# A change to a kernel

A Trainium2 kernel in Tile for eight cores. Each change is traced through the code before it is run; then its result is given, and at the end why.

## The inputs

From the reference program:

~~~python
kernel_name = 'mk_flamingo_gated_d1_seqx_r4_635fb9'
~~~

The reference program's inputs, by name, type and shape, before any split over the cores:

~~~text
x: bfloat16 [32, 128, 512]
ctx_512: bfloat16 [32, 128, 128]
g_xattn: bfloat16 [1]
g_ffn: bfloat16 [1]
L0_xattn_Wq: bfloat16 [2048, 512]
L0_xattn_w_kc_q: bfloat16 [16, 128, 384]
L0_xattn_w_kc_kv: bfloat16 [16, 128, 128]
L0_xattn_W_qr: bfloat16 [16, 384, 64]
L0_xattn_W_kr: bfloat16 [16, 128, 64]
L0_xattn_Wo: bfloat16 [512, 2048]
L0_ffn_router: bfloat16 [512, 8]
L0_ffn_w_up_gate: bfloat16 [8, 512, 704]
L0_ffn_w_down: bfloat16 [8, 352, 512]
L0_ffn_shared_w_up_gate: bfloat16 [512, 2816]
L0_ffn_shared_w_down: bfloat16 [1408, 512]
~~~

## The kernel

This version passes the check below.

~~~python
import numpy as np
import ml_dtypes
import concourse.bass as bass
from concourse import mybir
from concourse.kernels.custom_comms.mesh import tile_mesh_allgather_device
from concourse.libnrt import PhysicalAddress, get_dma_mask_from_physical, logical_to_physical_core_id
F32 = mybir.dt.float32
F16 = mybir.dt.float16
BF16 = mybir.dt.bfloat16
I32 = mybir.dt.int32
U32 = mybir.dt.uint32
ACT = mybir.ActivationFunctionType
ALU = mybir.AluOpType
AX = mybir.AxisListType
GROUPS = [list(range(8))]
NSTAT = 8
NOVF = 7
NBLK = NSTAT + NOVF
CAP = 1280.0
EPS = 1e-5
def input_shard_spec():
    all8 = ("core_a", "core_b", "hbm")
    return {
        "x": (all8, None, None),
        "ctx_512": (all8, None, None),
        "L0_xattn_Wq": (all8, None),
        "L0_xattn_w_kc_q": (all8, None, None),
        "L0_xattn_W_qr": (all8, None, None),
        "L0_xattn_w_kc_kv": (all8, None, None),
        "L0_xattn_Wo": (None, all8),
    }
def _tables():
    inv = 1.0 / 10000.0 ** (np.arange(0, 128, 2, dtype=np.float32) / 128)
    fr = np.arange(128, dtype=np.float32)[:, None] * inv[None]
    sin = np.repeat(np.sin(fr), 2, -1).astype(np.float32)
    cos = np.repeat(np.cos(fr), 2, -1).astype(np.float32)
    sinr = np.concatenate([-sin[:, :64], sin[:, 64:]], -1)
    ident = np.eye(128, dtype=np.float32)
    upper = (np.arange(128)[:, None] < np.arange(128)[None]).astype(np.float32)
    iota8 = np.tile(np.arange(8, dtype=np.float32)[None], (128, 1))
    iota16 = np.tile(np.arange(16, dtype=np.float32)[None], (128, 1))
    stat = np.tile(128.0 * np.arange(8, dtype=np.float32)[None], (128, 1))
    f32 = np.concatenate([cos, sinr, iota8, iota16, stat, 896.0 - stat], 1).astype(np.float32)
    ones = np.ones((128, 128), np.float32)
    f16 = np.concatenate([ident, upper, ones], 1).astype(np.float16)
    mask = np.zeros((8, 16, 8, 8), np.float32)
    for r in range(8):
        mask[r, :, :r, :] = 1.0
    return f32, f16, ident.astype(ml_dtypes.bfloat16), mask.reshape(8, -1)
def _root_route(arm):
    rank = arm.logical % 8
    root = logical_to_physical_core_id(arm.logical - rank, arm.node_id_4, trn_type="TRN2")
    pa = PhysicalAddress.from_phys(root, node_id=arm.node_id_4)
    legal = get_dma_mask_from_physical(arm.pa.phys, root)
    picked = [e for e in range(16) if legal >> e & 1][:8]
    assert len(picked) == 8
    return rank, {"pid": pa.pnc, "routing_id": pa.rid, "dma_engine_mask": sum(1 << e for e in picked)}
def kernel(tc, ins, outs):
    nc = tc.nc
    out = outs[0]
    f32np, f16np, idbf_np, mask_np = _tables()
    c32_d = nc.inline_tensor(f32np, name="c32tab")
    c16_d = nc.inline_tensor(f16np, name="c16tab")
    idb_d = nc.inline_tensor(idbf_np, name="idbtab")
    msk_d = nc.inline_tensor(mask_np, name="msktab")
    def act_copy(o, i):
        return nc.scalar.activation(o, i, ACT.Copy)
    def dve_copy(o, i):
        return nc.vector.tensor_copy(o, i)
    def after(later, earlier):
        tc.add_manual_dep(later.ins, earlier.ins.name, mybir.DependencyInfo(mybir.DependencyClass.Sync, mybir.DependencyReason.DATA), reason="bulk load behind the exchanges")
    with (
        tc.tile_pool(name="per", bufs=1) as per,
        tc.tile_pool(name="wst", bufs=5) as wst,
        tc.tile_pool(name="dr", bufs=1, space=bass.MemoryType.DRAM) as dr,
        tc.psum_pool(name="ps", bufs=1) as psp,
    ):
        nbuf = {"sc": 4, "cx": 2, "tp": 1, "po": 1}
        def ps(shape, dt=F32, tag="sc"):
            return psp.tile(shape, dt, name=f"ps_{tag}", tag=tag, bufs=nbuf[tag])
        pre_cm = tc.tile_pool(name="att", bufs=1)
        att = pre_cm.__enter__()
        at2_cm = tc.tile_pool(name="at2", bufs=2)
        at2 = at2_cm.__enter__()
        pre_cm2 = tc.tile_pool(name="pre", bufs=1)
        pre = pre_cm2.__enter__()
        wkq = pre.tile([128, 2, 384], BF16, name="wkq")
        nc.sync.dma_start(out=wkq[:], in_=ins["L0_xattn_w_kc_q"].rearrange("h k q -> k h q"))
        idb = per.tile([128, 128], BF16, name="idb")
        nc.scalar.dma_start(out=idb[:], in_=idb_d[:, :])
        wqr = pre.tile([128, 2, 3, 64], BF16, name="wqr")
        nc.sync.dma_start(out=wqr[:], in_=ins["L0_xattn_W_qr"].rearrange("h (j q) r -> q h j r", q=128))
        wq = pre.tile([128, 2, 512], BF16, name="wq")
        nc.scalar.dma_start(out=wq[:], in_=ins["L0_xattn_Wq"].rearrange("(h k) d -> k h d", k=128))
        c32 = per.tile([128, 296], F32, name="c32")
        nc.scalar.dma_start(out=c32[:], in_=c32_d[:, :])
        cx = pre.tile([128, 4, 128], BF16, name="cx")
        nc.sync.dma_start(out=cx[:], in_=ins["ctx_512"].rearrange("t p d -> p t d"))
        c16 = per.tile([128, 384], F16, name="c16")
        nc.scalar.dma_start(out=c16[:], in_=c16_d[:, :])
        id16 = c16[:, 0:128]
        upper = c16[:, 128:256]
        ones = c16[:, 256:384]
        cosT = c32[:, 0:128]
        sinT = c32[:, 128:256]
        iota8 = c32[:, 256:264]
        iota16 = c32[:, 264:280]
        stat8 = c32[:, 280:288]
        ovf8 = c32[:, 288:296]
        xb = per.tile([128, 4, 512], BF16, name="xb")
        for t in range(0, 4, 2):
            nc.sync.dma_start(out=xb[:, t:t + 2], in_=ins["x"][t:t + 2].rearrange("t p d -> p t d"))
        wkr = pre.tile([128, 16, 64], BF16, name="wkr")
        nc.scalar.dma_start(out=wkr[:], in_=ins["L0_xattn_W_kr"].rearrange("h d r -> d h r"))
        gsc = per.tile([128, 2], BF16, name="gsc")
        nc.scalar.dma_start(out=gsc[:, 0:1], in_=ins["g_xattn"][:].partition_broadcast(128))
        nc.scalar.dma_start(out=gsc[:, 1:2], in_=ins["g_ffn"][:].partition_broadcast(128))
        wo = pre.tile([128, 4, 256], BF16, name="wo")
        wkv = pre.tile([128, 2, 128], BF16, name="wkv")
        rtr = per.tile([128, 4, 8], BF16, name="rtr")
        msk = per.tile([16, 64], F32, name="msk")
        pid = nc.sync.partition_id()
        mh = per.tile([128, 4], F32, name="mh")
        nc.gpsimd.memset(mh[:], -0.5)
        zt = per.tile([128, 512], F16, name="zt")
        nc.gpsimd.memset(zt[:], 0.0)
        one8 = per.tile([128, 8], F32, name="one8")
        nc.gpsimd.memset(one8[:], 1.0)
        xg = dr.tile([NBLK * 128, 512], F16, name="xg")
        og = dr.tile([NBLK * 128, 512], F16, name="og")
        x1 = per.tile([128, 4, 512], F32, name="x1")
        xn2 = per.tile([128, 4, 512], F16, name="xn2")
        xn2T = per.tile([128, 4, 512], F16, name="xn2T")
        wsu = per.tile([128, 4, 2816], BF16, name="wsu")
        wsd = per.tile([128, 11, 512], BF16, name="wsd")
        th = per.tile([128, 2], F32, name="th")
        def ln_stats(src, st, t):
            nc.vector.bn_stats(st[:, t, 0:6], src)
            nc.vector.bn_aggr(st[:, t, 6:8], st[:, t, 0:6])
        def rstd_of(st, t0, t1):
            nc.vector.tensor_scalar_add(st[:, t0:t1, 8:9], st[:, t0:t1, 7:8], EPS)
            nc.gpsimd.tensor_tensor(st[:, t0:t1, 9:10], st[:, t0:t1, 8:9], mh[:, t0:t1].unsqueeze(2), ALU.pow)
        order_cm = tc.manual_schedule(engines={mybir.EngineType.PE, mybir.EngineType.Activation, mybir.EngineType.DVE, mybir.EngineType.Pool})
        order_cm.__enter__()
        warm = per.tile([128, 8], F32, name="warm")
        nc.scalar.activation(warm[:], one8[:], ACT.Exp)
        kvr = att.tile([128, 4, 128], F16, name="kvr")
        ta = pre.tile([128, 4, 128], F32, name="ta")
        tb = pre.tile([128, 4, 128], F32, name="tb")
        nc.gpsimd.tensor_tensor(ta[:], cx[:], cosT.unsqueeze(1).to_broadcast([128, 4, 128]), ALU.mult)
        wkT = pre.tile([128, 6, 128], BF16, name="wkT")
        pt = ps([128, 6, 128], BF16)
        for h in range(2):
            for j in range(3):
                nc.tensor.transpose(pt[:, h * 3 + j, :], wkq[:, h, j * 128:(j + 1) * 128], idb[:])
        dve_copy(wkT[:], pt[:])
        pp = ps([128, 2, 64])
        for h in range(2):
            for j in range(3):
                nc.tensor.matmul(pp[:, h, :], wkT[:, h * 3 + j, :], wqr[:, h, j, :], start=(j == 0), stop=(j == 2))
        ph = pre.tile([128, 2, 64], F16, name="ph")
        dve_copy(ph[:], pp[:])
        pw = ps([128, 4, 2, 64])
        for c in range(4):
            for h in range(2):
                nc.tensor.matmul(pw[:, c, h, :], wq[:, h, c * 128:(c + 1) * 128], ph[:, h, :], start=True, stop=True)
        wf_m = pre.tile([128, 512], F16, name="wf_m")
        act_copy(wf_m[:], pw[:].rearrange("p c h r -> p (c h r)"))
        wf = pre.tile([128, 8, 512], F16, name="wf")
        tile_mesh_allgather_device(tc, wf[:], wf_m[:], "R p f -> S p R f", replica_groups=GROUPS)
        st1 = pre.tile([128, 4, 10], F32, name="st1")
        xn = pre.tile([128, 4, 512], F16, name="xn")
        xnT = pre.tile([128, 4, 512], F16, name="xnT")
        nc.vector.tensor_tensor(tb[:, :, 0:64], cx[:, :, 64:128], sinT[:, 0:64].unsqueeze(1).to_broadcast([128, 4, 64]), ALU.mult)
        nc.vector.tensor_tensor(tb[:, :, 64:128], cx[:, :, 0:64], sinT[:, 64:128].unsqueeze(1).to_broadcast([128, 4, 64]), ALU.mult)
        ln_stats(xb[:, 0, :], st1, 0)
        nc.vector.tensor_tensor(kvr[:], ta[:], tb[:], ALU.add)
        ln_stats(xb[:, 1, :], st1, 1)
        rstd_of(st1, 0, 2)
        kvT = pre.tile([128, 512], F16, name="kvT")
        pt = ps([128, 512], F16, "tp")
        for b in range(4):
            nc.tensor.transpose(pt[:, b * 128:(b + 1) * 128], kvr[:, b, :], id16)
        gate = dve_copy(kvT[:], pt[:])
        after(nc.sync.dma_start(out=wo[:], in_=ins["L0_xattn_Wo"].rearrange("(c p) k -> p c k", p=128)), gate)
        after(nc.sync.dma_start(out=wkv[:], in_=ins["L0_xattn_w_kc_kv"].rearrange("h k d -> k h d")), gate)
        krT = att.tile([128, 8, 512], F16, name="krT")
        qrT = att.tile([128, 8, 512], F16, name="qrT")
        ln_stats(xb[:, 2, :], st1, 2)
        ln_stats(xb[:, 3, :], st1, 3)
        rstd_of(st1, 2, 4)
        nc.scalar.activation(th[:], gsc[:], ACT.Tanh)
        for p in range(8):
            pk = ps([128, 512], F32, "cx" if p % 3 == 2 else "sc")
            nc.tensor.matmul(pk[:], wkr[:, 2 * p:2 * p + 2, :].rearrange("d h r -> d (h r)"), kvT[:], start=True, stop=True)
            act_copy(krT[:, p, :], pk[:])
        for t in range(4):
            nc.vector.tensor_scalar(xn[:, t, :], xb[:, t, :], st1[:, t, 6:7], st1[:, t, 9:10], ALU.subtract, ALU.mult)
        for cc in range(2):
            pt = ps([128, 2, 512], F16)
            for c2 in range(2):
                c = cc * 2 + c2
                for t in range(4):
                    nc.tensor.transpose(pt[:, c2, t * 128:(t + 1) * 128], xn[:, t, c * 128:(c + 1) * 128], id16)
            (dve_copy if cc == 0 else act_copy)(xnT[:, cc * 2:cc * 2 + 2, :], pt[:])
        woT = pre.tile([128, 2, 512], BF16, name="woT")
        pt = ps([128, 2, 512], BF16)
        for h in range(2):
            for c in range(4):
                nc.tensor.transpose(pt[:, h, c * 128:(c + 1) * 128], wo[:, c, h * 128:(h + 1) * 128], idb[:])
        act_copy(woT[:], pt[:])
        g_m = pre.tile([128, 1024], F16, name="g_m")
        gw = att.tile([128, 8, 1024], F16, name="gw")
        def fold_out():
            for h in range(2):
                pg = ps([128, 512])
                nc.tensor.matmul(pg[:], wkv[:, h, :], woT[:, h, :], start=True, stop=True)
                nc.scalar.activation(g_m[:, h * 512:(h + 1) * 512], pg[:], ACT.Copy, scale=th[:, 0:1])
            tile_mesh_allgather_device(tc, gw[:], g_m[:], "R p f -> S p R f", replica_groups=GROUPS, stream="g")
        def q_rope(p, copy):
            pq = ps([128, 512], F32, "cx")
            for c in range(4):
                nc.tensor.matmul(pq[:], wf[:, p, c * 128:(c + 1) * 128], xnT[:, c, :], start=(c == 0), stop=(c == 3))
            return copy(qrT[:, p, :], pq[:])
        st2 = per.tile([128, 4, 10], F32, name="st2")
        G = [dict() for _ in range(8)]
        B = [dict() for _ in range(4)]
        def scores(i):
            b, q4 = divmod(i, 2)
            sl = slice(b * 128, (b + 1) * 128)
            g = G[i]
            g["ex"] = at2.tile([128, 8, 128], F16, name="ex", bufs=3)
            for n in ("nmx", "sm", "rc"):
                g[n] = at2.tile([128, 8], F32, name=n, bufs=3)
            g["sc"] = [ps([128, 4, 128]), ps([128, 4, 128])]
            for p4 in range(4):
                p = q4 * 4 + p4
                for h2 in range(2):
                    nc.tensor.matmul(g["sc"][h2][:, p4, :], qrT[64 * h2:64 * h2 + 64, p, sl], krT[64 * h2:64 * h2 + 64, p, sl], start=True, stop=True)
        def maxes(i):
            g = G[i]
            for h2 in range(2):
                nc.vector.tensor_reduce(g["nmx"][:, h2 * 4:h2 * 4 + 4], g["sc"][h2][:], AX.X, ALU.max, negate=True)
        def exps(i, h2):
            g = G[i]
            for p4 in range(4):
                s = h2 * 4 + p4
                nc.scalar.activation(g["ex"][:, s, :], g["sc"][h2][:, p4, :], ACT.Exp, bias=g["nmx"][:, s:s + 1], accum_out=g["sm"][:, s:s + 1])
        def normalise(i, h2):
            g = G[i]
            if h2 == 0:
                g["an"] = at2.tile([128, 8, 128], F16, name="an")
            s4 = slice(h2 * 4, h2 * 4 + 4)
            nc.vector.reciprocal(g["rc"][:, s4], g["sm"][:, s4])
            nc.gpsimd.tensor_tensor(g["an"][:, s4, :], g["ex"][:, s4, :], g["rc"][:, s4].unsqueeze(2).to_broadcast([128, 4, 128]), ALU.mult)
        def transposes(i):
            g = G[i]
            pt = ps([128, 8, 128], F16, "tp")
            for s in range(8):
                nc.tensor.transpose(pt[:, s, :], g["an"][:, s, :], id16)
            g["aT"] = at2.tile([128, 8, 128], F16, name="aT")
            dve_copy(g["aT"][:], pt[:])
        def context(i):
            b, q4 = divmod(i, 2)
            g = G[i]
            if q4 == 0:
                B[b]["ct"] = at2.tile([128, 8, 2, 128], F16, name="ct")
            g["pc"] = []
            for hf in range(2):
                pc = ps([128, 4, 128], F32, "cx")
                nc.tensor.matmul(pc[:].rearrange("p a s -> p (a s)"), kvr[:, b, :], g["aT"][:, hf * 4:hf * 4 + 4, :].rearrange("p a s -> p (a s)"), start=True, stop=True)
                g["pc"].append(pc)
        def context_out(i):
            b, q4 = divmod(i, 2)
            for hf in range(2):
                (act_copy if hf or q4 else dve_copy)(B[b]["ct"][:, q4 * 4:q4 * 4 + 4, hf, :], G[i]["pc"][hf][:])
        def outproj(i, n0, n1):
            b, q4 = divmod(i, 2)
            if q4 == 0 and n0 == 0:
                B[b]["po"] = ps([128, 512], F32, "po")
            for n in range(n0, n1):
                p, hf = q4 * 4 + n % 4, n // 4
                nc.tensor.matmul(B[b]["po"][:], B[b]["ct"][:, p, hf, :], gw[:, p, hf * 512:hf * 512 + 512], start=(q4 == 0 and n == 0), stop=(q4 == 1 and n == 7))
        def residual(b):
            nc.vector.tensor_tensor(x1[:, b, :], B[b]["po"][:], xb[:, b, :], ALU.add)
        def ln2(b):
            ln_stats(x1[:, b, :], st2, b)
            rstd_of(st2, b, b + 1)
        def ln_apply(b):
            nc.vector.tensor_scalar(xn2[:, b, :], x1[:, b, :], st2[:, b, 6:7], st2[:, b, 9:10], ALU.subtract, ALU.mult)
        def ln_transpose(b):
            B[b]["lt"] = ps([128, 4, 128], F16, "tp" if b == 3 else "cx")
            for c in range(4):
                nc.tensor.transpose(B[b]["lt"][:, c, :], xn2[:, b, c * 128:(c + 1) * 128], id16)
        def ln_transpose_out(b):
            dve_copy(xn2T[:, :, b * 128:(b + 1) * 128], B[b]["lt"][:])
        mx = per.tile([128, 4, 8], F32, name="mx")
        mi = per.tile([128, 4, 8], U32, name="mi")
        oh = per.tile([128, 4, 2, 8], F32, name="oh")
        oc = per.tile([128, 9, 8], F16, name="oc")
        nc.gpsimd.memset(oc[:, 0, :], 0.0)
        def logits(t):
            pl = ps([128, 8], F32, "tp")
            for c in range(4):
                nc.tensor.matmul(pl[:], xn2T[:, c, t * 128:(t + 1) * 128], rtr[:, c, :], start=(c == 0), stop=(c == 3))
            nc.vector.max(mx[:, t, :], pl[:])
            nc.vector.max_index(mi[:, t, :], mx[:, t, :], pl[:])
            nc.vector.tensor_tensor(oh[:, t], iota8.unsqueeze(1).to_broadcast([128, 2, 8]), mi[:, t, 0:2].unsqueeze(2).to_broadcast([128, 2, 8]), ALU.is_equal)
            nc.vector.tensor_tensor(oc[:, 5 + t, :], oh[:, t, 0], oh[:, t, 1], ALU.add)
            nc.vector.tensor_tensor(oc[:, t + 1, :], oc[:, t, :], oc[:, 5 + t, :], ALU.add)
        S = [dict() for _ in range(11)]
        def shared_mm(j, s0, s1):
            for kind in (0, 1):
                if s0 == 0:
                    S[j][kind] = ps([128, 512], F32, "cx" if j == 2 else "sc")
                z = S[j][kind]
                o = 1408 * kind + j * 128
                for c in range(4):
                    nc.tensor.matmul(z[:, s0:s1], wsu[:, c, o:o + 128], xn2T[:, c, s0:s1], start=(c == 0), stop=(c == 3))
        W = [None] * NBLK
        late = {}
        def load_block_weights(b, e, eng):
            pool = late["pool"] if b % 8 >= 5 else wst
            wb = pool.tile([128, 4 * 704 + 3 * 512], BF16, name="wb")
            W[b] = wb
            return [
                eng.dma_start(out=wb[:, 0:2816].rearrange("p (c m) -> p c m", c=4), in_=ins["L0_ffn_w_up_gate"][e, :, :].rearrange("o (c p) m -> p (o c) m", p=128)),
                eng.dma_start(out=wb[:, 2816:3840].rearrange("p (c m) -> p c m", c=2), in_=ins["L0_ffn_w_down"][e, 0:256, :].rearrange("o (c p) m -> p (o c) m", p=128)),
                eng.dma_start(out=wb[0:96, 3840:4352], in_=ins["L0_ffn_w_down"][e, 256:352, :].rearrange("o p m -> (o p) m")),
            ]
        for p in range(4):
            gate = q_rope(p, dve_copy)
            if p == 0:
                fold_out()
        bulk = [
            nc.sync.dma_start(out=wsu[:], in_=ins["L0_ffn_shared_w_up_gate"].rearrange("(c p) m -> p c m", p=128)),
            nc.sync.dma_start(out=xg[:, :].rearrange("(b p) f -> p b f", p=128), in_=zt[:].unsqueeze(1).to_broadcast([128, NBLK, 512])),
            nc.sync.dma_start(out=rtr[:], in_=ins["L0_ffn_router"].rearrange("(c p) e -> p c e", p=128)),
            nc.sync.dma_start(out=msk[:], in_=msk_d[bass.ds(pid, 1), :].rearrange("o (p f) -> (o p) f", p=16)),
        ]
        for b in range(5):
            bulk += load_block_weights(b, slice(b, b + 1), nc.sync)
        bulk.append(nc.sync.dma_start(out=wsd[:], in_=ins["L0_ffn_shared_w_down"].rearrange("(j p) n -> p j n", p=128)))
        for load in bulk:
            after(load, gate)
        scores(0)
        maxes(0)
        for p in range(4, 8):
            q_rope(p, dve_copy if p > 4 else act_copy)
        for g in range(9):
            even = g % 2 == 0
            if g >= 4 and even:
                residual((g - 4) // 2)
            if g >= 1:
                transposes(g - 1)
            if g + 1 < 8:
                scores(g + 1)
            if g < 8:
                exps(g, 0)
                normalise(g, 0)
            if g >= 2:
                outproj(g - 2, 0, 3)
            if g >= 1:
                context(g - 1)
            if g + 1 < 8:
                maxes(g + 1)
            if g >= 6 and even:
                ln_transpose_out((g - 6) // 2)
            if g < 8:
                exps(g, 1)
                normalise(g, 1)
            if g >= 1:
                context_out(g - 1)
            if g >= 6 and even:
                logits((g - 6) // 2)
            if g == 8:
                shared_mm(0, 0, 256)
            if g >= 5 and not even:
                ln_apply((g - 5) // 2)
            if g >= 2:
                outproj(g - 2, 3, 8)
            if g >= 5 and not even:
                ln_transpose((g - 5) // 2)
            if g >= 4 and even:
                ln2((g - 4) // 2)
        ln_apply(2)
        outproj(7, 0, 8)
        residual(3)
        ln_transpose(2)
        ln_transpose_out(2)
        ln2(3)
        shared_mm(1, 0, 256)
        for j in range(2):
            shared_mm(j, 256, 384)
        logits(2)
        ln_apply(3)
        shared_mm(2, 0, 384)
        ln_transpose(3)
        ln_transpose_out(3)
        shared_mm(0, 384, 512)
        logits(3)
        for j in range(1, 3):
            shared_mm(j, 384, 512)
        pre_cm2.__exit__(None, None, None)
        order_cm.__exit__(None, None, None)
        at2_cm.__exit__(None, None, None)
        pre_cm.__exit__(None, None, None)
        with tc.tile_pool(name="moe", bufs=1) as moe, tc.tile_pool(name="blk", bufs=3) as blk, tc.tile_pool(name="wst2", bufs=3) as wst2:
            late["pool"] = wst2
            for b in range(5, 8):
                load_block_weights(b, slice(b, b + 1), nc.sync)
            hsT = moe.tile([128, 11, 512], F16, name="hsT")
            def shared_act(j, spare_dve=False):
                sg = blk.tile([128, 512], F16, name="sg")
                nc.scalar.activation(sg[:], S[j][0][:], ACT.Silu)
                if spare_dve:
                    su = blk.tile([128, 512], F16, name="su")
                    act_copy(su[:], S[j][1][:])
                    nc.gpsimd.tensor_tensor(hsT[:, j, :], su[:], sg[:], ALU.mult)
                else:
                    nc.vector.tensor_tensor(hsT[:, j, :], S[j][1][:], sg[:], ALU.mult)
            for j in range(3):
                shared_act(j, True)
            pr = ps([128, 5, 8], F32, "po")
            nc.tensor.matmul(pr[:, 4, :], ones, oc[:, 4, :], start=True, stop=True)
            nc.tensor.matmul(pr[:, 0:4, :].rearrange("p a e -> p (a e)"), ones, oc[:, 0:4, :].rearrange("p a e -> p (a e)"), start=True, stop=False)
            nc.tensor.matmul(pr[:, 0:4, :].rearrange("p a e -> p (a e)"), upper, oc[:, 5:9, :].rearrange("p a e -> p (a e)"), start=False, stop=True)
            shared_mm(3, 0, 512)
            rk = moe.tile([128, 5, 8], F32, name="rk")
            dve_copy(rk[:], pr[:])
            cnt = rk[:, 4, :]
            nb = moe.tile([128, 4, 8], F32, name="nb")
            rks = moe.tile([128, 4, 8], F32, name="rks")
            sl4 = moe.tile([128, 4, 8], F32, name="sl4")
            tmp = moe.tile([128, 4, 2, 8], F32, name="tmp")
            sli = moe.tile([128, 8], I32, name="sli")
            nc.vector.tensor_scalar(nb[:, 0, :], cnt, 128.0, None, ALU.is_gt)
            nc.vector.tensor_tensor(rks[:], rk[:, 0:4, :], stat8.unsqueeze(1).to_broadcast([128, 4, 8]), ALU.add)
            for j in range(2, 4):
                nc.vector.scalar_tensor_tensor(nb[:, 0, :], cnt, 128.0 * j, nb[:, 0, :], ALU.is_gt, ALU.add)
            nc.vector.tensor_tensor_scan(nb[:, 1, :], one8[:], nb[:, 0, :], 0.0, ALU.mult, ALU.add)
            nc.vector.tensor_tensor(nb[:, 2, :], nb[:, 1, :], nb[:, 0, :], ALU.subtract)
            nc.vector.scalar_tensor_tensor(nb[:, 3, :], nb[:, 2, :], 128.0, ovf8, ALU.mult, ALU.add)
            nc.vector.scalar_tensor_tensor(sl4[:], rk[:, 0:4, :], 127.5, nb[:, 3, :].unsqueeze(1).to_broadcast([128, 4, 8]), ALU.is_ge, ALU.mult)
            nc.vector.tensor_tensor(sl4[:], sl4[:], rks[:], ALU.add)
            nc.vector.tensor_tensor(tmp[:], oh[:], sl4[:].unsqueeze(2).to_broadcast([128, 4, 2, 8]), ALU.mult)
            with nc.allow_low_precision("whole slot numbers below 1920"):
                nc.vector.tensor_reduce(sli[:], tmp[:].rearrange("p t k e -> p (t k) e"), AX.X, ALU.add)
            scat = []
            for t in range(4):
                for k in range(2):
                    i = nc.gpsimd.indirect_dma_start(
                        out=xg[:, :], out_offset=bass.IndirectOffsetOnAxis(ap=sli[:, t * 2 + k:t * 2 + k + 1], axis=0),
                        in_=xn2[:, t, :], in_offset=None)
                    for j in scat:
                        tc.declare_no_dep(i.ins, j.ins, reason="rows of distinct slots")
                    scat.append(i)
            be = moe.tile([128, 8, 8], F32, name="be")
            nc.vector.tensor_tensor(be[:], iota16[:, 0:8].unsqueeze(2).to_broadcast([128, 8, 8]), nb[:, 1, :].unsqueeze(1).to_broadcast([128, 8, 8]), ALU.is_ge)
            bef = moe.tile([128, 8], F32, name="bef")
            nc.vector.tensor_reduce(bef[:], be[:], AX.X, ALU.add)
            bei = moe.tile([128, 8], I32, name="bei")
            nc.vector.tensor_scalar(bei[:], bef[:], 7.0, None, ALU.min)
            shared_act(3, True)
            cm = moe.tile([16, 8], F32, name="cm")
            dve_copy(cm[:], rk[0:16, 4, :])
            call = moe.tile([16, 8, 8], F32, name="call")
            tile_mesh_allgather_device(tc, call[:], cm[:], "R p f -> S p R f", replica_groups=GROUPS)
            for j in range(4, 11):
                shared_mm(j, 0, 512)
                shared_act(j)
            XB, XT, HT = {}, [None] * NBLK, [None] * NBLK
            def load_xg(q):
                n = min(2, NBLK - 2 * q)
                XB[q] = blk.tile([128, 2, 512], F16, name="xgb", bufs=4)
                nc.sync.dma_start(out=XB[q][:, 0:n, :], in_=xg[q * 256:q * 256 + n * 128, :].rearrange("(b p) f -> p b f", p=128))
            def stage_a(b):
                pt = ps([128, 4, 128], F16, "tp")
                for c in range(4):
                    nc.tensor.transpose(pt[:, c, :], XB[b // 2][:, b % 2, c * 128:(c + 1) * 128], id16)
                XT[b] = blk.tile([128, 4, 128], F16, name="xgT")
                dve_copy(XT[b][:], pt[:])
            def stage_b(b):
                wb = W[b]
                pgt = ps([128, 3, 128])
                pup = ps([128, 3, 128])
                for half, pz in ((0, pgt), (1, pup)):
                    for j in range(3):
                        for c in range(4):
                            o = c * 704 + half * 352 + j * 128
                            nc.tensor.matmul(pz[:, j, :], wb[:, o:o + 128], XT[b][:, c, :], start=(c == 0), stop=(c == 3))
                sgb = blk.tile([128, 3, 128], F16, name="sgb")
                nc.scalar.activation(sgb[:], pgt[:], ACT.Silu)
                HT[b] = blk.tile([128, 3, 128], F16, name="hT")
                nc.vector.tensor_tensor(HT[b][:], pup[:], sgb[:], ALU.mult)
            def stage_c(b):
                wb = W[b]
                pd = ps([128, 512], F32, "cx")
                for j in range(3):
                    k = 128 if j < 2 else 96
                    nc.tensor.matmul(pd[:], HT[b][0:k, j, :], wb[0:k, 2816 + j * 512:2816 + (j + 1) * 512], start=(j == 0), stop=(j == 2))
                ob = blk.tile([128, 512], F16, name="ob")
                act_copy(ob[:], pd[:])
                nc.scalar.dma_start(out=og[b * 128:(b + 1) * 128, :], in_=ob[:])
            for q in range(4):
                load_xg(q)
            stage_a(0)
            stage_a(1)
            for b in range(NBLK):
                if b % 2 == 0 and b // 2 + 4 < 8:
                    load_xg(b // 2 + 4)
                if b + 8 < NBLK:
                    j = b
                    e = nc.sync.value_load(bei[0:1, j:j + 1], min_val=0, max_val=7)
                    load_block_weights(b + 8, bass.ds(e, 1), nc.sync)
                stage_b(b)
                if b + 2 < NBLK:
                    stage_a(b + 2)
                if b >= 1:
                    stage_c(b - 1)
            stage_c(NBLK - 1)
            cmk = moe.tile([16, 8, 8], F32, name="cmk")
            nc.vector.tensor_tensor(cmk[:], call[:], msk[:].rearrange("p (r e) -> p r e", r=8), ALU.mult)
            cps = moe.tile([16, 8], F32, name="cps")
            nc.vector.tensor_reduce(cps[:], cmk[:].rearrange("p r e -> p e r"), AX.X, ALU.add)
            e0 = moe.tile([16, 128], F32, name="e0")
            nc.vector.memset(e0[:], 0.0625)
            pv = ps([128, 8], F32, "po")
            nc.tensor.matmul(pv[:], e0[:], cps[:], start=True, stop=True)
            gp = moe.tile([128, 4, 8], F32, name="gp")
            nc.vector.tensor_tensor(gp[:], rk[:, 0:4, :], pv[:].unsqueeze(1).to_broadcast([128, 4, 8]), ALU.add)
            nc.vector.tensor_scalar(gp[:], gp[:], CAP - 0.5, None, ALU.is_lt)
            nc.vector.tensor_tensor(tmp[:], oh[:], gp[:].unsqueeze(2).to_broadcast([128, 4, 2, 8]), ALU.mult)
            vld = moe.tile([128, 4, 2], F32, name="vld")
            nc.vector.tensor_reduce(vld[:].rearrange("p t k -> p (t k)"), tmp[:].rearrange("p t k e -> p (t k) e"), AX.X, ALU.add)
            dl = moe.tile([128, 4], F32, name="dl")
            nc.vector.tensor_tensor(dl[:], mx[:, :, 0], mx[:, :, 1], ALU.subtract)
            tz = moe.tile([128, 4], F32, name="tz")
            nc.scalar.activation(tz[:], dl[:], ACT.Tanh, scale=0.5)
            wt = moe.tile([128, 4, 2], F32, name="wt")
            nc.vector.tensor_scalar(wt[:, :, 0], tz[:], 0.5, 0.5, ALU.mult, ALU.add)
            nc.vector.tensor_scalar(wt[:, :, 1], tz[:], -0.5, 0.5, ALU.mult, ALU.add)
            nc.vector.tensor_tensor(wt[:], wt[:], vld[:], ALU.mult)
            nc.vector.tensor_scalar(wt[:], wt[:], th[:, 1:2], None, ALU.mult)
            ok = {}
            for t in range(4):
                for k in range(2):
                    ok[t, k] = moe.tile([128, 512], F16, name=f"ok{t}{k}")
                    nc.gpsimd.indirect_dma_start(
                        out=ok[t, k][:], out_offset=None, in_=og[:, :],
                        in_offset=bass.IndirectOffsetOnAxis(ap=sli[:, t * 2 + k:t * 2 + k + 1], axis=0))
            fin = moe.tile([128, 4, 512], BF16, name="fin")
            every = moe.tile([128, 4, 8, 512], BF16, name="every")
            with tc.collective(replica_groups=GROUPS, shared_outs=[every[:]], sems=4) as cc:
                pd = []
                for t in range(4):
                    pd.append(ps([128, 512]))
                    for j in range(11):
                        nc.tensor.matmul(pd[t][:], hsT[:, j, t * 128:(t + 1) * 128], wsd[:, j, :], start=(j == 0), stop=(j == 10))
                for t in range(4):
                    acc = x1[:, t, :]
                    steps = [(pd[t][:], th[:, 1:2]), (ok[t, 0][:], wt[:, t, 0:1]), (ok[t, 1][:], wt[:, t, 1:2])]
                    if t >= 2:
                        steps = steps[1:] + steps[:1]
                    for i, (v, w) in enumerate(steps):
                        nc.vector.scalar_tensor_tensor(acc if i < 2 else fin[:, t, :], v, w, acc, ALU.mult, ALU.add)
                    for arm in tc.SwitchCoreId([mybir.EngineType.Pool, mybir.EngineType.SP]):
                        rank, route = _root_route(arm)
                        cc.remote_dma(every[:, t, rank, :], fin[:, t, :], remote_sem=cc.sems[t], **route)
                        if rank == 0:
                            cc.wait_inc(cc.sems[t], 64, acquire=[every[:, t]])
                            nc.sync.dma_start(out=out.rearrange("(r t) p f -> p r t f", t=4)[:, :, t, :], in_=every[:, t])
~~~

## The check

Each version is built for the chip and then run in the instruction-level simulator with its race detector on. The run must end, and the outputs must be finite and agree with the reference within bounds. A version can fail by a data race, a semaphore race, a deadlock, NaN or inf, wrong values, a read of memory that it has not written, or a refusal by the build. The simulator fills memory that was never written with NaN and refuses most reads of bytes that still belong to an earlier tile. Tile gives a tile its slot at its first write; tiles of one tag take their slots in the order in which the code first writes them, while other ready work may be reordered; a deadlock over slots is found when the kernel is built. The race detector takes semaphore waits and drains, with what follows from them, as order. Queue order serves between TensorE's matmuls and transposes, except in the row-tile case below; on another engine it does not order a compute instruction's write after an earlier compute instruction's read, whatever the distance. It also counts as data races, when nothing orders them, two engines on one PSUM bank and 32-partition quadrant, reads included; two matmuls from different row tiles of one tiling mode into one bank and quadrant; and two Pool instructions in which different Q7 cores both read or both write the same 16 partitions, the cores being counted from each operand's start partition. A wait on an engine's compute instruction covers its earlier compute instructions. Most reads of SBUF or PSUM bytes last written under another tensor's name are refused, padding included.

## Change 1, to the kernel above

~~~diff
--- before.py
+++ after.py
@@ -40,7 +40,7 @@
     iota8 = np.tile(np.arange(8, dtype=np.float32)[None], (128, 1))
     iota16 = np.tile(np.arange(16, dtype=np.float32)[None], (128, 1))
     stat = np.tile(128.0 * np.arange(8, dtype=np.float32)[None], (128, 1))
-    f32 = np.concatenate([cos, sinr, iota8, iota16, stat, 896.0 - stat], 1).astype(np.float32)
+    f32 = np.concatenate([cos, sinr, iota8, iota16, stat, 896.0 - stat, 4.0 * stat], 1).astype(np.float32)
     ones = np.ones((128, 128), np.float32)
     f16 = np.concatenate([ident, upper, ones], 1).astype(np.float16)
     mask = np.zeros((8, 16, 8, 8), np.float32)
@@ -92,7 +92,7 @@
         nc.sync.dma_start(out=wqr[:], in_=ins["L0_xattn_W_qr"].rearrange("h (j q) r -> q h j r", q=128))
         wq = pre.tile([128, 2, 512], BF16, name="wq")
         nc.scalar.dma_start(out=wq[:], in_=ins["L0_xattn_Wq"].rearrange("(h k) d -> k h d", k=128))
-        c32 = per.tile([128, 296], F32, name="c32")
+        c32 = per.tile([128, 304], F32, name="c32")
         nc.scalar.dma_start(out=c32[:], in_=c32_d[:, :])
         cx = pre.tile([128, 4, 128], BF16, name="cx")
         nc.sync.dma_start(out=cx[:], in_=ins["ctx_512"].rearrange("t p d -> p t d"))
@@ -107,6 +107,7 @@
         iota16 = c32[:, 264:280]
         stat8 = c32[:, 280:288]
         ovf8 = c32[:, 288:296]
+        base8 = c32[:, 296:304]
         xb = per.tile([128, 4, 512], BF16, name="xb")
         for t in range(0, 4, 2):
             nc.sync.dma_start(out=xb[:, t:t + 2], in_=ins["x"][t:t + 2].rearrange("t p d -> p t d"))
@@ -122,11 +123,11 @@
         pid = nc.sync.partition_id()
         mh = per.tile([128, 4], F32, name="mh")
         nc.gpsimd.memset(mh[:], -0.5)
-        zt = per.tile([128, 512], F16, name="zt")
+        zt = pre.tile([128, 512], F16, name="zt")
         nc.gpsimd.memset(zt[:], 0.0)
         one8 = per.tile([128, 8], F32, name="one8")
         nc.gpsimd.memset(one8[:], 1.0)
-        xg = dr.tile([NBLK * 128, 512], F16, name="xg")
+        xg = dr.tile([32 * 128, 512], F16, name="xg")
         og = dr.tile([NBLK * 128, 512], F16, name="og")
         x1 = per.tile([128, 4, 512], F32, name="x1")
         xn2 = per.tile([128, 4, 512], F16, name="xn2")
@@ -298,16 +299,39 @@
         mi = per.tile([128, 4, 8], U32, name="mi")
         oh = per.tile([128, 4, 2, 8], F32, name="oh")
         oc = per.tile([128, 9, 8], F16, name="oc")
-        nc.gpsimd.memset(oc[:, 0, :], 0.0)
+        nc.gpsimd.tensor_scalar(oc[:, 0, :], iota8, 4.0, None, ALU.mult)
+        rk = per.tile([128, 5, 8], F32, name="rk")
+        slx = per.tile([128, 8], I32, name="slx")
+        tmpx = per.tile([128, 4, 2, 8], F32, name="tmpx")
+        scat = []
         def logits(t):
-            pl = ps([128, 8], F32, "tp")
+            pl = ps([128, 2, 8], F32, "tp")
             for c in range(4):
-                nc.tensor.matmul(pl[:], xn2T[:, c, t * 128:(t + 1) * 128], rtr[:, c, :], start=(c == 0), stop=(c == 3))
-            nc.vector.max(mx[:, t, :], pl[:])
-            nc.vector.max_index(mi[:, t, :], mx[:, t, :], pl[:])
+                nc.tensor.matmul(pl[:, 0, :], xn2T[:, c, t * 128:(t + 1) * 128], rtr[:, c, :], start=(c == 0), stop=(c == 3))
+            if t == 1:
+                ranks(0, pl[:, 1, :])
+            nc.vector.max(mx[:, t, :], pl[:, 0, :])
+            nc.vector.max_index(mi[:, t, :], mx[:, t, :], pl[:, 0, :])
+            if t == 1:
+                dispatch(0, pl[:, 1, :])
             nc.vector.tensor_tensor(oh[:, t], iota8.unsqueeze(1).to_broadcast([128, 2, 8]), mi[:, t, 0:2].unsqueeze(2).to_broadcast([128, 2, 8]), ALU.is_equal)
             nc.vector.tensor_tensor(oc[:, 5 + t, :], oh[:, t, 0], oh[:, t, 1], ALU.add)
             nc.vector.tensor_tensor(oc[:, t + 1, :], oc[:, t, :], oc[:, 5 + t, :], ALU.add)
+        def ranks(t, pr):
+            nc.tensor.matmul(pr, ones, oc[:, t, :], start=True, stop=False)
+            nc.tensor.matmul(pr, upper, oc[:, 5 + t, :], start=False, stop=True)
+        def dispatch(t, pr):
+            nc.vector.tensor_tensor(tmpx[:, t], oh[:, t], pr.unsqueeze(1).to_broadcast([128, 2, 8]), ALU.mult)
+            with nc.allow_low_precision("whole slot numbers below 4096"):
+                nc.vector.tensor_reduce(slx[:, 2 * t:2 * t + 2], tmpx[:, t], AX.X, ALU.add)
+            for k in range(2):
+                i = nc.gpsimd.indirect_dma_start(
+                    out=xg[:, :], out_offset=bass.IndirectOffsetOnAxis(ap=slx[:, t * 2 + k:t * 2 + k + 1], axis=0),
+                    in_=xn2[:, t, :], in_offset=None)
+                for j in scat:
+                    tc.declare_no_dep(i.ins, j.ins, reason="rows of distinct slots")
+                scat.append(i)
+            nc.vector.tensor_tensor(rk[:, t, :], pr, base8, ALU.subtract)
         S = [dict() for _ in range(11)]
         def shared_mm(j, s0, s1):
             for kind in (0, 1):
@@ -334,7 +358,7 @@
                 fold_out()
         bulk = [
             nc.sync.dma_start(out=wsu[:], in_=ins["L0_ffn_shared_w_up_gate"].rearrange("(c p) m -> p c m", p=128)),
-            nc.sync.dma_start(out=xg[:, :].rearrange("(b p) f -> p b f", p=128), in_=zt[:].unsqueeze(1).to_broadcast([128, NBLK, 512])),
+            nc.sync.dma_start(out=xg[:, :].rearrange("(b p) f -> p b f", p=128), in_=zt[:].unsqueeze(1).to_broadcast([128, 32, 512])),
             nc.sync.dma_start(out=rtr[:], in_=ins["L0_ffn_router"].rearrange("(c p) e -> p c e", p=128)),
             nc.sync.dma_start(out=msk[:], in_=msk_d[bass.ds(pid, 1), :].rearrange("o (p f) -> (o p) f", p=16)),
         ]
@@ -387,20 +411,28 @@
         outproj(7, 0, 8)
         residual(3)
         ln_transpose(2)
+        ln2(3)
+        pr = ps([128, 4, 8], F32, "po")
+        ranks(1, pr[:, 1, :])
         ln_transpose_out(2)
-        ln2(3)
         shared_mm(1, 0, 256)
+        dispatch(1, pr[:, 1, :])
+        ln_apply(3)
         for j in range(2):
             shared_mm(j, 256, 384)
-        logits(2)
-        ln_apply(3)
-        shared_mm(2, 0, 384)
         ln_transpose(3)
         ln_transpose_out(3)
+        logits(2)
+        shared_mm(2, 0, 384)
         shared_mm(0, 384, 512)
         logits(3)
-        for j in range(1, 3):
-            shared_mm(j, 384, 512)
+        ranks(2, pr[:, 2, :])
+        dispatch(2, pr[:, 2, :])
+        shared_mm(1, 384, 512)
+        ranks(3, pr[:, 3, :])
+        dispatch(3, pr[:, 3, :])
+        nc.tensor.matmul(pr[:, 0, :], ones, oc[:, 4, :], start=True, stop=True)
+        shared_mm(2, 384, 512)
         pre_cm2.__exit__(None, None, None)
         order_cm.__exit__(None, None, None)
         at2_cm.__exit__(None, None, None)
@@ -421,13 +453,8 @@
                     nc.vector.tensor_tensor(hsT[:, j, :], S[j][1][:], sg[:], ALU.mult)
             for j in range(3):
                 shared_act(j, True)
-            pr = ps([128, 5, 8], F32, "po")
-            nc.tensor.matmul(pr[:, 4, :], ones, oc[:, 4, :], start=True, stop=True)
-            nc.tensor.matmul(pr[:, 0:4, :].rearrange("p a e -> p (a e)"), ones, oc[:, 0:4, :].rearrange("p a e -> p (a e)"), start=True, stop=False)
-            nc.tensor.matmul(pr[:, 0:4, :].rearrange("p a e -> p (a e)"), upper, oc[:, 5:9, :].rearrange("p a e -> p (a e)"), start=False, stop=True)
+            nc.vector.tensor_tensor(rk[:, 4, :], pr[:, 0, :], base8, ALU.subtract)
             shared_mm(3, 0, 512)
-            rk = moe.tile([128, 5, 8], F32, name="rk")
-            dve_copy(rk[:], pr[:])
             cnt = rk[:, 4, :]
             nb = moe.tile([128, 4, 8], F32, name="nb")
             rks = moe.tile([128, 4, 8], F32, name="rks")
@@ -446,21 +473,21 @@
             nc.vector.tensor_tensor(tmp[:], oh[:], sl4[:].unsqueeze(2).to_broadcast([128, 4, 2, 8]), ALU.mult)
             with nc.allow_low_precision("whole slot numbers below 1920"):
                 nc.vector.tensor_reduce(sli[:], tmp[:].rearrange("p t k e -> p (t k) e"), AX.X, ALU.add)
-            scat = []
-            for t in range(4):
-                for k in range(2):
-                    i = nc.gpsimd.indirect_dma_start(
-                        out=xg[:, :], out_offset=bass.IndirectOffsetOnAxis(ap=sli[:, t * 2 + k:t * 2 + k + 1], axis=0),
-                        in_=xn2[:, t, :], in_offset=None)
-                    for j in scat:
-                        tc.declare_no_dep(i.ins, j.ins, reason="rows of distinct slots")
-                    scat.append(i)
             be = moe.tile([128, 8, 8], F32, name="be")
             nc.vector.tensor_tensor(be[:], iota16[:, 0:8].unsqueeze(2).to_broadcast([128, 8, 8]), nb[:, 1, :].unsqueeze(1).to_broadcast([128, 8, 8]), ALU.is_ge)
             bef = moe.tile([128, 8], F32, name="bef")
             nc.vector.tensor_reduce(bef[:], be[:], AX.X, ALU.add)
             bei = moe.tile([128, 8], I32, name="bei")
             nc.vector.tensor_scalar(bei[:], bef[:], 7.0, None, ALU.min)
+            nb4 = moe.tile([128, 8], F32, name="nb4")
+            nc.vector.tensor_scalar(nb4[:], nb[:, 0, :], -1.0, 4.0, ALU.mult, ALU.add)
+            bq = moe.tile([128, 8, 8], F32, name="bq")
+            nc.vector.tensor_tensor(bq[:], be[:], nb4[:].unsqueeze(1).to_broadcast([128, 8, 8]), ALU.mult)
+            qf = moe.tile([128, 8], F32, name="qf")
+            nc.vector.tensor_reduce(qf[:], bq[:], AX.X, ALU.add)
+            nc.vector.scalar_tensor_tensor(qf[:], qf[:], 1.0, iota8, ALU.add, ALU.add)
+            qi = moe.tile([128, 8], I32, name="qi")
+            nc.vector.tensor_scalar(qi[:], qf[:], 31.0, 128.0, ALU.min, ALU.mult)
             shared_act(3, True)
             cm = moe.tile([16, 8], F32, name="cm")
             dve_copy(cm[:], rk[0:16, 4, :])
@@ -470,14 +497,21 @@
                 shared_mm(j, 0, 512)
                 shared_act(j)
             XB, XT, HT = {}, [None] * NBLK, [None] * NBLK
+            xg4 = xg[:, :].rearrange("(e q p) f -> p e q f", q=4, p=128)
             def load_xg(q):
-                n = min(2, NBLK - 2 * q)
-                XB[q] = blk.tile([128, 2, 512], F16, name="xgb", bufs=4)
-                nc.sync.dma_start(out=XB[q][:, 0:n, :], in_=xg[q * 256:q * 256 + n * 128, :].rearrange("(b p) f -> p b f", p=128))
+                XB[2 * q] = XB[2 * q + 1] = blk.tile([128, 2, 512], F16, name="xgb", bufs=4)
+                if q < 4:
+                    nc.sync.dma_start(out=XB[2 * q][:], in_=xg4[:, 2 * q:2 * q + 2, 0, :])
+                else:
+                    for b in range(2 * q, min(2 * q + 2, NBLK)):
+                        load_ovf(b)
+            def load_ovf(b):
+                o = nc.sync.value_load(qi[0:1, b - 8:b - 7], min_val=0, max_val=31 * 128)
+                nc.sync.dma_start(out=XB[b][:, b % 2, :], in_=xg[bass.ds(o, 128), :])
             def stage_a(b):
                 pt = ps([128, 4, 128], F16, "tp")
                 for c in range(4):
-                    nc.tensor.transpose(pt[:, c, :], XB[b // 2][:, b % 2, c * 128:(c + 1) * 128], id16)
+                    nc.tensor.transpose(pt[:, c, :], XB[b][:, b % 2, c * 128:(c + 1) * 128], id16)
                 XT[b] = blk.tile([128, 4, 128], F16, name="xgT")
                 dve_copy(XT[b][:], pt[:])
             def stage_b(b):
~~~

### Trace

1. Hunks in order.
- `_tables`: eight columns `4.0 * stat`; `c32` grows to 304 columns; `base8 = c32[:, 296:304]`.
- `zt` moves from `per` to `pre`; `xg` grows from 15 to 32 blocks.
- `oc[:, 0, :]` gets `iota8 * 4`; `rk`, `slx`, `tmpx` in `per`; `pl` becomes `[128, 2, 8]`, tag "tp"; new `ranks` and `dispatch`.
- Zero fill covers 32 blocks.
- Tail of the manual order: `pr` in "po", three rank/dispatch pairs, and `ln2(3)`, `ln_apply(3)`, `logits(2)` and `shared_mm` moved.
- Old rank matmuls, copy and scatters removed; `rk[:, 4, :]` from `pr[:, 0, :]`.
- `nb4`, `bq`, `qf`, `qi`; `load_xg`, `load_ovf`, `stage_a` index `XB` by block.

2. Table. Widths: 128+128+8+16+8+8+8 = 304, equal to the tile. `stat` is 128e, so `base8` is 512e. The DMA fills all 304 columns.

3. Seed. `ones` summed over 128 partitions of `oc[:, 0, :] = 4e` gives 512e. `oc[:, t, :]` carries 4e plus at most one per earlier token tile, at most 28+4, exact in fp16. `upper` adds the exclusive prefix within tile t. Thus `pr` = 512e + rank, with rank at most 511 and index at most 4095, inside 4096 rows. The Pool `tensor_scalar` reads SBUF and writes SBUF on aligned partitions: legal.

4. First dispatch. At g=6 `logits(0)` writes `oh[:, 0]`, `oc[:, 5]`, `oc[:, 1]`. At g=8 `logits(1)` runs four matmuls into `pl[:, 0, :]`, then `ranks(0, pl[:, 1, :])`. Does the second `start=True` damage the logits? The Trainium skill's PSUM page says `first_mm` clears bits, not data, and the logits group is already complete. DVE reads follow PE writes; the Tile notes give same-bank serialization within one tensor. At t=0, `pl[:, 1, :]` is neither written nor read. Closed.

5. `dispatch` operands. `tmpx[:, t]` multiplies SBUF `oh` by PSUM `pr`: one PSUM input. The int32 reduction stands under `allow_low_precision`. `rk[:, t, :] = pr - base8` again has one PSUM input. Scatter t=0 reads `xn2[:, 0]` (`ln_apply(0)`, g=5) and `slx[:, 0:2]`, both written. t=1 reads `oh[:, 1]`, finished after `dispatch(0)` in the same `logits(1)`, and `xn2[:, 1]` from g=7.

6. Scatter against zero fill. Could the earlier scatter overtake the larger fill? Both name `xg`; the first scatter depends on the fill and waits on Pool, and the later ones sit behind it on Pool. `declare_no_dep` names only scatter pairs. Rows are distinct: each (expert, rank) pair is unique. The fill's manual and data dependencies are `gate` and the `zt` memset, neither of which needs a later Pool instruction, so they close no cycle. `zt` in `pre` keeps its slot until its DMA has read it.

7. Does the longer Pool queue stall something circularly? After `dispatch(0)` come `ln2(2)`'s pow, then `ln2(3)`'s pow, then `dispatch(1)`. `ln_apply(3)` on DVE needs the pow of `ln2(3)`, placed ahead of `dispatch(1)`'s scatters. Those need `slx[:, 2:4]`, which DVE writes before `ln_apply(3)`. No cycle.

8. PE against DVE in the tail.
- PE: `outproj(7)`, `ln_transpose(2)`, `ranks(1)`, shared pieces, `ln_transpose(3)`, `logits(2)`, `shared_mm(2)`, `shared_mm(0)`, `logits(3)`, `ranks(2)`, `shared_mm(1)`, `ranks(3)`, `pr[:, 0]`, `shared_mm(2)`.
- DVE: `residual(3)`, `ln2(3)`, transpose-out 2, `dispatch(1)`, `ln_apply(3)`, transpose-out 3, `logits(2)`, `logits(3)`, `dispatch(2)`, `dispatch(3)`.

`ranks(1)` takes "po" after `residual(3)`, which needs only `outproj(7)`. "tp" passes from `pl` of t=1 (last read: `rk[:, 0]`) to transpose 3, `logits(2)`, `logits(3)`, each released by an earlier DVE item. "cx": the transpose of b=2 is drained before `shared_mm(2)` takes both slots. "sc": S0 and S1 hold the four slots, as `scores(7)` has been read by g=7. Every wait points backwards.

9. `pr` bank. `ranks(2)` and `ranks(3)` write the bank that DVE reads in `dispatch(1)` and `dispatch(2)`; same tensor, so the bank tracker orders them. Each start/stop pair is finished before the next start; earlier columns keep their data. `ranks(3)` needs `oc[:, 3]` and `oc[:, 8]`, the last matmul `oc[:, 4]`, all from `logits(2)` and `logits(3)`. `pr[:, 0, :]` is 512e + total; subtracting `base8` restores the count that `cnt` and `cm` expect.

10. Static blocks. `xg4[:, 2q:2q+2, 0, :]` takes rows 512e to 512e+127 for e = 2q, 2q+1: ranks 0 to 127. The unchanged `sli` sends gathers to 128e + rank in `og`, matching block b = e.

11. Overflow blocks. The wanted block is 4e + 1 + j − (overflow blocks of experts before e). `be[j, e']` is 1 exactly for those e' whose inclusive sum is at most j, i.e. e' < e, so sum(be·(4 − nb)) + 1 + j equals it. Example: counts 200 at e=2 and 300 at e=5; nb = 1 and 2. j=0: 8+0+1 = 9, expert 2's second block. j=1: 20−1+1+1 = 21; j=2: 22. Unused j=3: 32−3+1+3 = 33, clamped to 31, then ×128 = 3968; 3968+128 = 4096 stays in bounds, and its `og` rows are never gathered. The `og` side, 896 + rank + 128·(earlier blocks), gives 1024 for rank 128: consistent.

12. `XB` slots. q=4 is loaded at b=0, after `stage_a(0)` and `stage_a(1)` have read slot 0; q=5 at b=2 after stages 2 and 3. q=7 loads only b=14, half 0, and only that half is read. `qi[0:1, b - 8]` uses columns 0 to 6, written by DVE. The extra seven `value_load`s on SP depend on how registers are reused, which the lines do not show.

13. Space in the final phase is tight. Large parts: `per`+`wst` 102336, `hsT` 11264, `every` 32768, `ok` 8192, `fin` 4096, `blk` 25088, `wst2` 26112, small `moe` tiles about 2496: about 212352 of about 212,800. The change gives `per` −1024 +32+160+32+256 = −544 and `moe` −160+32+256+32+32 = +192, net −352. It fits. The attention phase, near 197500, gains 480 from the move and the new tiles, with room left (helper buffers are not printed).

14. Readers of the moved names. `rk` rows 0 to 3 come from dispatches 0 to 3 and row 4 after the manual region, before `cnt`, `rks`, `cm` and `gp`. The final capacity test sees the same rank values as before.

15. Weighing. The riskiest new access is the early scatter into `xg`, closed by the fill's dependency plus Pool order and by `pr` = 512e + rank. Index arithmetic, slots and space all close; the remaining doubt is SP register pressure and unseen tracking of the dynamic read. The forecast is a pass.

Verdict before the run: it passes the check (chance of passing: 83 in 100).

### Result

The version passed the check.

## Why change 1 passed

A near version produced NaN or inf:

~~~text
concourse.bass_interp.WorkerFailure: Worker process crashed during simulation: 1 (exit code 1), 2 (exit code 1), 3 (exit code 1), 4 (exit code 1), 5 (exit code 1), 6 (exit code 1), 7 (exit code 1), 8 (exit code 1)
Worker 1 raised bass_rust.NonfiniteError: xg_146 has 50688 nan elements, 38.671875%
(The other workers' errors are in this exception's `raised`, and on stderr.)
~~~

From that version to this one:

~~~diff
--- before.py
+++ after.py
@@ -124,4 +124,6 @@
         mh = per.tile([128, 4], F32, name="mh")
         nc.gpsimd.memset(mh[:], -0.5)
+        zt = pre.tile([128, 512], F16, name="zt")
+        nc.gpsimd.memset(zt[:], 0.0)
         one8 = per.tile([128, 8], F32, name="one8")
         nc.gpsimd.memset(one8[:], 1.0)
@@ -357,4 +359,5 @@
         bulk = [
             nc.sync.dma_start(out=wsu[:], in_=ins["L0_ffn_shared_w_up_gate"].rearrange("(c p) m -> p c m", p=128)),
+            nc.sync.dma_start(out=xg[:, :].rearrange("(b p) f -> p b f", p=128), in_=zt[:].unsqueeze(1).to_broadcast([128, 32, 512])),
             nc.sync.dma_start(out=rtr[:], in_=ins["L0_ffn_router"].rearrange("(c p) e -> p c e", p=128)),
             nc.sync.dma_start(out=msk[:], in_=msk_d[bass.ds(pid, 1), :].rearrange("o (p f) -> (o p) f", p=16)),
~~~

The easiest break is padding. The new `load_xg` reads whole 128-row blocks: `xg4[:, 2 * q:2 * q + 2, 0, :]` for two experts at once, and `xg[bass.ds(o, 128), :]` for overflow. The scatters write only rows that hold a token. The other rows are kept finite by the fill into `xg[:, :]` with `zt[:].unsqueeze(1).to_broadcast([128, 32, 512])`, which grew with `xg` from `NBLK` to 32 blocks. It also covers the last block, rows 3968 to 4095, to which unused overflow entries are clamped.

The near version lacks exactly `zt` and that fill. Its message gives 50688 NaN elements as 38.671875%, hence 131072 elements, or 256 rows of 512. That fits a two-block static load with 99 rows unwritten; which `q` is not printed. The deciding rule is the check's own: memory never written holds NaN.

The fill must also precede the early scatters. Both write `xg`, and `declare_no_dep` is given only pairs from `scat`, so Tile's tracked write dependency on the fill stays. Scattered rows are distinct because `pr` is 512e plus rank, with rank at most 511. Results of padding rows go to `og` rows that `sli` never names. What unfilled rows would do on a chip is not run.

The trace in hindsight. The nearest to the cause is step 6, with step 3's row bound: the fill comes before the scatters and no two scatters write one row; the near version tests that the fill is there, not that order. Step 1 notes that the fill covers 32 blocks, and step 11 that the clamped read ends at 4096, but no step says outright that the loads read rows no scatter writes and that only the fill makes them finite. The near version's NaN shows that gap.

Recounted: 21, 22 and 33 in step 11; 212352 and net −352 in step 13; all stand. Step 12 left SP registers for seven more `value_load` calls open, and step 15 the tracking of the dynamic read; the pass settles both for this build and simulator run.

To carry over. When a scatter buffer is enlarged or re-indexed and later read in whole blocks, check that its initial fill covers every row any load can reach, clamped dynamic offsets included, and is still ordered before the scatters.
